# A change to a kernel

A Trainium2 kernel in Tile for eight cores. Each change is traced through the code before it is run; then its result is given, and at the end why.

## The reference

~~~python
import numpy as np
import jax
import jax.numpy as jnp
def _softmax(x, axis=-1):
    return jax.nn.softmax(x, axis=axis)
def _gelu(x):
    return jax.nn.gelu(x, approximate=True)
def _silu(x):
    return jax.nn.silu(x)
def _sigmoid(x):
    return jax.nn.sigmoid(x)
def _layernorm(x, axis=-1, eps=1e-05):
    m = jnp.mean(x, axis=axis, keepdims=True)
    v = jnp.var(x, axis=axis, keepdims=True)
    return (x - m) / jnp.sqrt(v + eps)
def _scatter_add(tgt, idx, src, axis=0):
    return tgt.at[idx].add(src)
def _segment_sum(src, seg, n):
    return jax.ops.segment_sum(src, seg, n)
kernel_name = 'mk_cond_seq_d1_seqx_r2_bbc130'
def setup_float32(seed: int=0):
    np.random.seed(seed)
    _w = jnp.asarray
    def _rec_inputs():
        import jax
        import jax.numpy as jnp
        _rk = jax.random.key(0)
        x = -0.0002928 + 1 * jax.random.normal(jax.random.fold_in(_rk, 1), (2, 2048, 512), jnp.float32)
        _lenS = 2048 - jax.random.randint(jax.random.fold_in(_rk, 7), (2,), 0, max(1, 2048 // 4) + 1, jnp.int32)
        _lenS2 = 2048 - jax.random.randint(jax.random.fold_in(_rk, 8), (2,), 0, max(1, 2048 // 4) + 1, jnp.int32)
        cond_1024 = 0.000887014 + 1.03683 * jax.random.normal(jax.random.fold_in(_rk, 11), (2, 512), jnp.float32)
        return (x, cond_1024)
    x, cond_1024 = _rec_inputs()
    def _L0_cond_setup():
        import jax, jax.numpy as jnp
        import numpy as np
        D = 512
        H = 16
        DH = D // H
        FF = int(D * 2.0)
        EPS = 1e-06
        def _ln(t):
            mu = jnp.mean(t, axis=-1, keepdims=True)
            var = jnp.mean((t - mu) ** 2, axis=-1, keepdims=True)
            return (t - mu) * jax.lax.rsqrt(var + EPS)
        key = jax.random.key(0)
        ks = jax.random.split(key, 16)
        B, L = (2, 1024)
        s = 0.02
        return {'x': jax.random.normal(ks[0], (B, L, D), jnp.float32), 'c': jax.random.normal(ks[1], (B, 1, D), jnp.float32), 'Wq': jax.random.normal(ks[2], (D, D), jnp.float32) * s, 'bq': jnp.zeros((D,), jnp.float32), 'Wk': jax.random.normal(ks[3], (D, D), jnp.float32) * s, 'bk': jnp.zeros((D,), jnp.float32), 'Wv': jax.random.normal(ks[4], (D, D), jnp.float32) * s, 'bv': jnp.zeros((D,), jnp.float32), 'Wo': jax.random.normal(ks[5], (D, D), jnp.float32) * s, 'bo': jnp.zeros((D,), jnp.float32), 'W1': jax.random.normal(ks[6], (D, FF), jnp.float32) * s, 'b1': jnp.zeros((FF,), jnp.float32), 'W2': jax.random.normal(ks[7], (FF, D), jnp.float32) * s, 'b2': jnp.zeros((D,), jnp.float32), 'Wada': jax.random.normal(ks[8], (D, 6 * D), jnp.float32) * s, 'bada': jnp.zeros((6 * D,), jnp.float32)}
    _L0_cond_all = _L0_cond_setup()
    _L0_cond_in = {k: v for k, v in _L0_cond_all.items() if k in ('Wq', 'bq', 'Wk', 'bk', 'Wv', 'bv', 'Wo', 'bo', 'W1', 'b1', 'W2', 'b2', 'Wada', 'bada')}
    del _L0_cond_all
    return {'x': x, 'cond_1024': cond_1024, 'L0_cond_Wq': _L0_cond_in['Wq'], 'L0_cond_bq': _L0_cond_in['bq'], 'L0_cond_Wk': _L0_cond_in['Wk'], 'L0_cond_bk': _L0_cond_in['bk'], 'L0_cond_Wv': _L0_cond_in['Wv'], 'L0_cond_bv': _L0_cond_in['bv'], 'L0_cond_Wo': _L0_cond_in['Wo'], 'L0_cond_bo': _L0_cond_in['bo'], 'L0_cond_W1': _L0_cond_in['W1'], 'L0_cond_b1': _L0_cond_in['b1'], 'L0_cond_W2': _L0_cond_in['W2'], 'L0_cond_b2': _L0_cond_in['b2'], 'L0_cond_Wada': _L0_cond_in['Wada'], 'L0_cond_bada': _L0_cond_in['bada']}
def reference_float32(x, cond_1024, L0_cond_Wq, L0_cond_bq, L0_cond_Wk, L0_cond_bk, L0_cond_Wv, L0_cond_bv, L0_cond_Wo, L0_cond_bo, L0_cond_W1, L0_cond_b1, L0_cond_W2, L0_cond_b2, L0_cond_Wada, L0_cond_bada):
    import jax
    import jax.numpy as jnp
    def _L0_cond_ref(x, c, Wq, bq, Wk, bk, Wv, bv, Wo, bo, W1, b1, W2, b2, Wada, bada):
        import jax, jax.numpy as jnp
        import numpy as np
        D = 512
        H = 16
        DH = D // H
        FF = int(D * 2.0)
        EPS = 1e-06
        def _ln(t):
            mu = jnp.mean(t, axis=-1, keepdims=True)
            var = jnp.mean((t - mu) ** 2, axis=-1, keepdims=True)
            return (t - mu) * jax.lax.rsqrt(var + EPS)
        B, L, _ = x.shape
        ada = jax.nn.silu(c) @ Wada + bada
        shift_msa, scale_msa, gate_msa, shift_mlp, scale_mlp, gate_mlp = jnp.split(ada, 6, axis=-1)
        h = _ln(x) * (1.0 + scale_msa) + shift_msa
        q = (h @ Wq + bq).reshape(B, L, H, DH)
        k = (h @ Wk + bk).reshape(B, L, H, DH)
        v = (h @ Wv + bv).reshape(B, L, H, DH)
        scale = 1.0 / np.sqrt(DH).astype(np.float32)
        scores = jnp.einsum('blhe,bshe->bhls', q, k)
        A = jax.nn.softmax(scale * scores, axis=-1)
        out = jnp.einsum('bhls,bshd->blhd', A, v)
        out = jnp.transpose(out, (0, 2, 1, 3)).reshape(B, L, H * DH)
        x = x + gate_msa * (out @ Wo + bo)
        h2 = _ln(x) * (1.0 + scale_mlp) + shift_mlp
        m = jax.nn.gelu(h2 @ W1 + b1, approximate=False) @ W2 + b2
        return x + gate_mlp * m
    x = _L0_cond_ref(x, cond_1024[:, None, :], L0_cond_Wq, L0_cond_bq, L0_cond_Wk, L0_cond_bk, L0_cond_Wv, L0_cond_bv, L0_cond_Wo, L0_cond_bo, L0_cond_W1, L0_cond_b1, L0_cond_W2, L0_cond_b2, L0_cond_Wada, L0_cond_bada)
    return x
_drawn_inputs = setup_float32
def setup_float32(seed=0):
    import zlib
    import numpy as np
    out = dict(_drawn_inputs(seed))
    spreads = {'L0_cond_bq': (0.0, 0.8),
     'L0_cond_bk': (0.0, 0.8),
     'L0_cond_bv': (0.0, 0.666),
     'L0_cond_bo': (0.0, 0.272),
     'L0_cond_b1': (0.0, 0.72),
     'L0_cond_b2': (0.0, 0.296),
     'L0_cond_bada': (0.0, 0.318)}
    factors = {'L0_cond_Wq': 8.0, 'L0_cond_Wk': 8.0, 'L0_cond_Wv': 3.212}
    for name, (base, spread) in spreads.items():
        noise = np.random.default_rng([zlib.crc32(name.encode()), seed]).standard_normal(out[name].shape)
        drawn = base * np.exp(spread * noise) if base else spread * noise
        out[name] = jnp.asarray(drawn.astype(out[name].dtype))
    for name, factor in factors.items():
        out[name] = (out[name] * factor).astype(out[name].dtype)
    return out
def setup_inputs():
    return {k: jnp.asarray(v).astype(jnp.bfloat16) for k, v in setup_float32(0).items()}
def reference(**inputs):
    out = reference_float32(**{k: v.astype(jnp.float32) for k, v in inputs.items()})
    return jax.tree.map(lambda v: v.astype(jnp.bfloat16), out)
~~~

## The kernel

This version passes the check below.

~~~python
from concourse import mybir
import concourse.bass as bass
from concourse.masks import make_identity
BF = mybir.dt.bfloat16
F32 = mybir.dt.float32
AF = mybir.ActivationFunctionType
OP = mybir.AluOpType
PE = mybir.EngineType.PE
ACT = mybir.EngineType.Activation
GROUPS = [list(range(8))]
D, L, FF = 512, 2048, 1024
EPS = 1e-6
SCALE = 32 ** -0.5
SHIFT = 70.0
SUM_MIN, SUM_MAX = 1e-28, 1e33
def input_shard_spec():
    hp = ("core_b", "hbm")
    return {
        "x": ("core_a", None, None),
        "L0_cond_Wada": (None, ("core_a", "core_b", "hbm")),
        "L0_cond_bada": (("core_a", "core_b", "hbm"),),
        "L0_cond_Wq": (None, hp),
        "L0_cond_Wk": (None, hp),
        "L0_cond_Wv": (None, hp),
        "L0_cond_bq": (hp,),
        "L0_cond_bk": (hp,),
        "L0_cond_bv": (hp,),
    }
def kernel(tc, ins, outs):
    nc = tc.nc
    x, cond = ins["x"], ins["cond_1024"]
    W = {k: ins["L0_cond_" + k] for k in
         ("Wq", "bq", "Wk", "bk", "Wv", "bv", "Wo", "bo", "W1", "b1", "W2", "b2", "Wada", "bada")}
    out = outs[0]
    pid = nc.partition_id()
    with tc.sbuf_pool(name="const", bufs=1) as cp, tc.sbuf_pool(name="work", bufs=2) as wp, \
            tc.psum_pool(name="ps", bufs=1) as ps, tc.manual_schedule():
        nc.scalar.preload_act_table_set("natural_log_exp_and_others")
        ident = cp.tile([128, 128], BF, name="ident")
        make_identity(nc, ident[:])
        bsel = nc.vector.partition_id() // 4
        xg = [cp.tile([128, 2, 2, 512], BF, name=f"xg{g}") for g in range(4)]
        rowa = cp.tile([16, 128], BF, name="rowa")
        rowb = cp.tile([16, 128], BF, name="rowb")
        wada = cp.tile([128, 4, 384], BF, name="wada")
        wqkv = cp.tile([128, 3, 4, 128], BF, name="wqkv")
        wo = cp.tile([128, 4, 512], BF, name="wo")
        w1 = cp.tile([128, 4, 1024], BF, name="w1")
        w2 = cp.tile([128, 8, 512], BF, name="w2")
        bvb = cp.tile([128, 128], BF, name="bvb")
        brow = cp.tile([128, 2, 512], BF, name="brow")
        xown = cp.tile([128, 4, 512], BF, name="xown")
        xv = x[0].rearrange("(i b m a t) d -> a b i t m d", b=2, m=2, a=2, t=2)
        def ldx(g, t, eng):
            eng.dma_start(out=xg[g][:, t], in_=xv[g // 2, g % 2, :, t])
        def row(v):
            return v.rearrange("(k p) -> k p", p=128)
        nc.scalar.dma_start(out=rowa[0:8, :], in_=cond.rearrange("b (k p) -> (b k) p", p=128))
        nc.scalar.dma_start(out=rowa[8:11, :], in_=row(W["bada"][:]))
        nc.sync.dma_start(out=wada[:], in_=W["Wada"][:, :].rearrange("(k p) d -> p k d", p=128))
        ldx(0, 0, nc.sync)
        ldx(0, 1, nc.sync)
        def ldw(i):
            return nc.sync.dma_start(out=wqkv[:, i], in_=W[("Wq", "Wk", "Wv")[i]][:, :].rearrange("(k p) d -> p k d", p=128))
        ldw(1)
        ldw(0)
        nc.scalar.dma_start(out=rowb[0:1, :], in_=row(W["bq"][:]))
        nc.scalar.dma_start(out=rowb[1:2, :], in_=row(W["bk"][:]))
        nc.scalar.dma_start(out=rowb[2:10, :], in_=row(W["b1"][:]))
        def late_loads():
            first = ldw(2)
            nc.sync.dma_start(out=bvb[:], in_=W["bv"][:].rearrange("(o d) -> o d", o=1).broadcast_to([128, 128]))
            for g in (1, 2, 3):
                for t in range(2):
                    ldx(g, t, nc.sync)
            nc.sync.dma_start(out=wo[:], in_=W["Wo"][:, :].rearrange("(k p) d -> p k d", p=128))
            nc.sync.dma_start(out=w1[:], in_=W["W1"][:, :].rearrange("(k p) d -> p k d", p=128))
            nc.sync.dma_start(out=w2[:], in_=W["W2"][:, :].rearrange("(k p) d -> p k d", p=128))
            for i, src in enumerate((W["bo"][:], W["b2"][:])):
                nc.sync.dma_start(out=brow[:, i, :], in_=src.rearrange("(o d) -> o d", o=1).broadcast_to([128, 512]))
            nc.sync.dma_start(
                out=xown[:],
                in_=x[0].rearrange("(j h p) d -> p h j d", j=4, p=128)[:, :, bass.ds(pid % 4, 1), :].rearrange("p h j d -> p h (j d)"))
            return first
        zeros = cp.tile([128, 512], BF, name="zeros")
        nc.vector.memset(zeros[:], 0.0)
        ones = cp.tile([128, 128], BF, name="ones")
        nc.vector.memset(ones[:], 1.0)
        mhalf = cp.tile([128, 4], F32, name="mhalf")
        nc.gpsimd.memset(mhalf[:], -0.5)
        QT = cp.tile([128, 4, 512], BF, name="QT")
        KT = cp.tile([128, 2048], BF, name="KT")
        VO = cp.tile([128, 16, 4, 64], BF, name="VO")
        nc.gpsimd.memset(VO[:].rearrange("p t h e -> p (t h) e")[:, :, 32:64], 1.0)
        Q2 = [cp.tile([128, 2, 512], BF, name=f"Q2_{h}") for h in range(2)]
        K2 = [cp.tile([128, 2048], BF, name=f"K2_{h}") for h in range(2)]
        nc.vector.memset(Q2[0][:], 0.0)
        nc.vector.memset(K2[0][:], 0.0)
        tail = []
        def mtile(name, shape=(128, 512), dt=F32):
            tag = "m"
            if tail:
                tail[0] += 1
                tag = "mS"[tail[0] % 2]
            return ps.tile(list(shape), dt, name=name, tag=tag, bufs=2)
        ada = cp.tile([128, 24], F32, name="ada")
        cols = cp.tile([128, 10], F32, name="cols")
        sc = cp.tile([128, 4, 2], BF, name="sc")
        ca = cp.tile([128, 11], F32, name="ca")
        every = cp.tile([128, 8, 6], F32, name="every")
        def cond1(during):
            pt = mtile("pt", dt=BF)
            nc.tensor.transpose(pt[:, 0:11], rowa[0:11, :], ident[0:11, 0:11])
            nc.vector.tensor_copy(out=ca[:], in_=pt[:, 0:11])
            sg = cp.tile([128, 8], F32, name="sg")
            nc.scalar.activation(out=sg[:], in_=ca[:, 0:8], func=AF.Exp, scale=-1.0)
            during()
            nc.vector.tensor_scalar_add(sg[:], sg[:], 1.0)
            nc.vector.reciprocal(out=sg[:], in_=sg[:])
            nc.vector.tensor_tensor(out=sc[:].rearrange("p k b -> p b k"), in0=sg[:].rearrange("p (b k) -> p b k", b=2),
                                    in1=ca[:, 0:8].rearrange("p (b k) -> p b k", b=2), op=OP.mult)
        def cond2():
            p = mtile("pa", (128, 3, 2))
            for m in range(3):
                for k in range(4):
                    nc.tensor.matmul(p[:, m, :], lhsT=wada[:, k, 128 * m:128 * m + 128], rhs=sc[:, k, :], start=(k == 0), stop=(k == 3))
            mine = cp.tile([128, 2, 3], F32, name="mine")
            made = nc.vector.tensor_tensor(out=mine[:].rearrange("p b m -> p m b"), in0=p[:],
                                           in1=ca[:, 8:11].unsqueeze(2).broadcast_to([128, 3, 2]), op=OP.add)
            with tc.collective(replica_groups=GROUPS, shared_outs=[every[:]], sems=1) as cc:
                (recv,) = cc.sems
                inc = cc.remote_dma_broadcast_einops(every[:], mine[:].rearrange("p b m -> p (b m)"), remote_sem=recv, repeat="R p f -> S p R f")
                cc.wait_inc(recv, inc, acquire=[every[:]])
            clear1()
            first = late_loads()
            tc.add_manual_dep(first.ins, made.ins.name, mybir.DependencyInfo(mybir.DependencyClass.Sync, mybir.DependencyReason.DATA),
                              reason="the bulk loads stay behind the small exchange")
        def cond3():
            pt = mtile("pt2", dt=BF)
            nc.tensor.transpose(pt[:, 0:10], rowb[0:10, :], ident[0:10, 0:10])
            nc.vector.tensor_copy(out=cols[:], in_=pt[:, 0:10])
            nc.vector.tensor_copy(out=ada[:].rearrange("p (r m) -> p r m", r=8), in_=every[:, :, bass.ds(bsel * 3, 3)])
        wqs = cp.tile([128, 3, 4, 128], BF, name="wqs")
        qkb = cp.tile([128, 2], F32, name="qkb")
        vb = cp.tile([128, 128], F32, name="vb")
        sh = cp.tile([128, 4], BF, name="sh")
        s1 = cp.tile([128, 4], F32, name="s1")
        def qkv_weights():
            nc.vector.tensor_scalar_add(s1[:], ada[:, 4:8], 1.0)
            nc.vector.tensor_copy(out=sh[:], in_=ada[:, 0:4])
            for k in range(4):
                nc.vector.tensor_scalar(out=wqs[:, 0:2, k, :], in0=wqkv[:, 0:2, k, :], scalar1=s1[:, k:k + 1], scalar2=None, op0=OP.mult)
            p = mtile("pb")
            for i in range(2):
                for k in range(4):
                    nc.tensor.matmul(p[:, i:i + 1], lhsT=wqkv[:, i, k, :], rhs=sh[:, k:k + 1], start=(k == 0), stop=(k == 3))
            nc.vector.tensor_tensor(out=qkb[:], in0=p[:, 0:2], in1=cols[:, 0:2], op=OP.add)
        def v_weights():
            for k in range(4):
                nc.vector.tensor_scalar(out=wqs[:, 2, k, :], in0=wqkv[:, 2, k, :], scalar1=s1[:, k:k + 1], scalar2=None, op0=OP.mult)
            shb = cp.tile([128, 4, 128], BF, name="shb")
            nc.vector.tensor_copy(out=shb[:], in_=sh[:].unsqueeze(2).broadcast_to([128, 4, 128]))
            p = mtile("pb2")
            for k in range(4):
                nc.tensor.matmul(p[:, 0:128], lhsT=shb[:, k, :], rhs=wqkv[:, 2, k, :], start=(k == 0), stop=(k == 3))
            nc.vector.tensor_tensor(out=vb[:], in0=p[:, 0:128], in1=bvb[:], op=OP.add)
        def rstd_act(mv, rs):
            n = rs.shape[1]
            lv = wp.tile([128, 4], F32, name="lv")
            nc.scalar.activation(out=lv[:, 0:n], in_=mv[:, :, 1], func=AF.Ln, bias=EPS)
            nc.scalar.activation(out=rs, in_=lv[:, 0:n], func=AF.Exp, scale=-0.5)
        def rstd_pool(mv, rs, R=slice(0, 128)):
            n = rs.shape[1]
            ve = wp.tile([128, 4], F32, name="ve")
            nc.vector.tensor_scalar_add(ve[R, 0:n], mv[:, :, 1], EPS)
            nc.gpsimd.tensor_tensor(out=rs, in0=ve[R, 0:n], in1=mhalf[R, 0:n], op=OP.pow)
        def neg_mean(mv, rs, nm):
            nc.vector.scalar_tensor_tensor(out=nm, in0=mv[:, :, 0], scalar=-1.0, in1=rs, op0=OP.mult, op1=OP.mult)
        xns, hTs, stat = {}, {}, {}
        def ln1_bn(g, hf, t):
            xf = xg[g][:].rearrange("p a b d -> p (a b) d")
            if t == 0:
                stat[g, hf] = [wp.tile([128, 2, 6], F32, name="st"), wp.tile([128, 2, 2], F32, name="mv"), wp.tile([128, 2], F32, name="rs")]
            nc.vector.bn_stats(out=stat[g, hf][0][:, t, :], in_=xf[:, 2 * hf + t, :])
        def ln1_rs(g, hf):
            st, mv, rs = stat[g, hf]
            for t in range(2):
                nc.vector.bn_aggr(out=mv[:, t, :], in_=st[:, t, :])
            (rstd_act if g < 2 else rstd_pool)(mv, rs[:])
        def ln1_stats(g, hf):
            for t in range(2):
                ln1_bn(g, hf, t)
            ln1_rs(g, hf)
        def ln1_xn(g, hf):
            if g not in xns:
                xns[g] = wp.tile([128, 4, 512], BF, name="xn")
            xn = xns[g]
            xf = xg[g][:].rearrange("p a b d -> p (a b) d")
            _, mv, rs = stat.pop((g, hf))
            nm = wp.tile([128, 2], F32, name="nm")
            neg_mean(mv, rs[:], nm[:])
            for t in range(2):
                o, x_ = xn[:, 2 * hf + t, :], xf[:, 2 * hf + t, :]
                if g == 0 and hf == 1:
                    nc.scalar.activation(out=o, in_=x_, func=AF.Identity, scale=rs[:, t:t + 1], bias=nm[:, t:t + 1])
                else:
                    eng = nc.gpsimd if (g > 0 and t == 1) else nc.vector
                    eng.tensor_scalar(out=o, in0=x_, scalar1=rs[:, t:t + 1], scalar2=nm[:, t:t + 1], op0=OP.mult, op1=OP.add)
        def tr1(g, t):
            if t == 0:
                hTs[g] = wp.tile([128, 4, 512], BF, name="hT", bufs=2)
            hT, xn = hTs[g], xns[g]
            p = ps.tile([128, 4, 128], BF, name="ptr0", tag="S", bufs=2) if g == 0 else mtile("ptr", (128, 4, 128), BF)
            for k in range(4):
                nc.tensor.transpose(p[:, k, :], xn[:, t, 128 * k:128 * k + 128], ident[:])
            if g < 3 or t % 2 == 1:
                nc.scalar.copy(out=hT[:, :, 128 * t:128 * t + 128], in_=p[:])
            else:
                nc.vector.tensor_copy(out=hT[:, :, 128 * t:128 * t + 128], in_=p[:])
        def proj(g):
            hT = hTs[g]
            a, b = g // 2, g % 2
            def nxt(t):
                if 0 < g < 3:
                    tr1(g + 1, t)
            p = mtile("pk")
            for k in range(4):
                nc.tensor.matmul(p[:], lhsT=wqs[:, 1, k, :], rhs=hT[:, k, :], start=(k == 0), stop=(k == 3))
            kc = slice(512 * g, 512 * g + 512)
            if g < 3:
                nc.scalar.activation(out=KT[:, kc], in_=p[:], func=AF.Identity, bias=qkb[:, 1:2])
            else:
                nc.vector.tensor_scalar(out=KT[:, kc], in0=p[:], scalar1=qkb[:, 1:2], scalar2=None, op0=OP.add)
            for j in range(2):
                nc.gpsimd.tensor_copy(out=K2[0][64 * j:64 * j + 32, kc], in_=KT[0:32, kc])
            if g == 1:
                ln1_stats(3, 0)
            yield 2048
            nxt(0)
            p = mtile("pq", (128, 2, 256))
            for k in range(4):
                nc.tensor.matmul(p[:], lhsT=wqs[:, 0, k, :], rhs=hT[:, k, :], start=(k == 0), stop=(k == 3))
            qc = slice(256 * b, 256 * b + 256)
            if g < 3:
                nc.scalar.activation(out=QT[:, 2 * a:2 * a + 2, qc], in_=p[:], func=AF.Identity, bias=qkb[:, 0:1])
            else:
                nc.vector.tensor_scalar(out=QT[:, 2 * a:2 * a + 2, qc], in0=p[:], scalar1=qkb[:, 0:1], scalar2=None, op0=OP.add)
            for j in range(2):
                nc.gpsimd.tensor_copy(out=Q2[0][64 * j:64 * j + 32, a, qc], in_=QT[0:32, 2 * a + j, qc])
            if g == 1:
                ln1_stats(3, 1)
            yield 2048
            nxt(1)
            p = mtile("pv", (128, 4, 128))
            for t in range(4):
                for k in range(4):
                    nc.tensor.matmul(p[:, t, :], lhsT=hT[:, k, 128 * t:128 * t + 128], rhs=wqs[:, 2, k, :], start=(k == 0), stop=(k == 3))
                if t == 1:
                    nxt(2)
                    yield 1024
            if g == 0:
                ln1_stats(1, 0)
                ln1_stats(1, 1)
            nc.vector.tensor_tensor(out=VO[:, 4 * g:4 * g + 4, :, 0:32], in0=p[:].rearrange("p t (h e) -> p t h e", h=4),
                                    in1=vb[:].rearrange("p (h e) -> p h e", h=4).unsqueeze(1).broadcast_to([128, 4, 4, 32]), op=OP.add)
            nxt(3)
            if g == 1:
                ln1_xn(3, 0)
                ln1_xn(3, 1)
            ready.append(g)
            if g == 3:
                replicate(1)
            yield 2048
        def clear1():
            nc.gpsimd.memset(Q2[1][:], 0.0)
            nc.gpsimd.memset(K2[1][:], 0.0)
        def replicate(h):
            for j in range(2):
                for a in range(2):
                    nc.sync.dma_start(out=Q2[h % 2][64 * j:64 * j + 32, a, :], in_=QT[32 * h:32 * h + 32, 2 * a + j, :])
                nc.sync.dma_start(out=K2[h % 2][64 * j:64 * j + 32, :], in_=KT[32 * h:32 * h + 32, :])
        b1c = cp.tile([128, 8], F32, name="b1c")
        b2r = cp.tile([128, 512], F32, name="b2r")
        xres = cp.tile([128, 4, 512], F32, name="xres")
        gm = cp.tile([128, 2, 512], BF, name="gm")
        def late():
            s2 = cp.tile([128, 4], F32, name="s2")
            sh2 = cp.tile([128, 4], BF, name="sh2")
            nc.vector.tensor_scalar_add(s2[:], ada[:, 16:20], 1.0)
            nc.vector.tensor_copy(out=sh2[:], in_=ada[:, 12:16])
            dgs = []
            for n, c0 in enumerate((8, 20)):
                dg = wp.tile([128, 4, 128], BF, name="dg", bufs=2)
                for m in range(4):
                    nc.vector.tensor_scalar(out=dg[:, m, :], in0=ident[:], scalar1=ada[:, c0 + m:c0 + m + 1], scalar2=None, op0=OP.mult)
                dgs.append(dg)
            yield "d", 2
            yield "lock"
            for n, dg in enumerate(dgs):
                p = mtile("pg")
                nc.tensor.matmul(p[:], lhsT=ones[:], rhs=dg[:].rearrange("p a b -> p (a b)"), start=True, stop=True)
                nc.vector.tensor_copy(out=gm[:, n, :], in_=p[:])
                yield 512
            for k in range(4):
                nc.vector.tensor_tensor(out=wo[:, k, :], in0=wo[:, k, :], in1=gm[:, 0, :], op=OP.mult)
            bor = cp.tile([128, 512], F32, name="bor")
            nc.gpsimd.tensor_tensor(out=bor[:], in0=brow[:, 0, :], in1=gm[:, 0, :], op=OP.mult)
            for c in range(4):
                nc.gpsimd.tensor_tensor(out=xres[:, c, :], in0=xown[:, c, :], in1=bor[:], op=OP.add)
            nc.gpsimd.tensor_tensor(out=b2r[:], in0=brow[:, 1, :], in1=gm[:, 1, :], op=OP.mult)
            for k in range(8):
                nc.gpsimd.tensor_tensor(out=w2[:, k, :], in0=w2[:, k, :], in1=gm[:, 1, :], op=OP.mult)
            p = mtile("pb1")
            for m in range(8):
                for k in range(4):
                    nc.tensor.matmul(p[:, m:m + 1], lhsT=w1[:, k, 128 * m:128 * m + 128], rhs=sh2[:, k:k + 1], start=(k == 0), stop=(k == 3))
                if m % 2:
                    yield 512
            nc.vector.tensor_tensor(out=b1c[:], in0=p[:, 0:8], in1=cols[:, 2:10], op=OP.add)
            for k in range(4):
                nc.vector.tensor_scalar(out=w1[:, k, :], in0=w1[:, k, :], scalar1=s2[:, k:k + 1], scalar2=None, op0=OP.mult)
            yield "unlock", 2
        def q_cols(h, part, j, c0, c1):
            q = Q2[h % 2][64 * j:64 * j + 64]
            if h < 3:
                return q[:, part, c0:c1]
            return q.rearrange("p a (m i) -> p a m i", m=4)[:, :, :, 64 * part:64 * part + 64]
        def s_unit(h, part, segs):
            s = ps.tile([128, 2, 512], F32, name="S", bufs=2)
            for kt, c0, c1, off in segs:
                for j in range(2):
                    for c in range(2):
                        o = s[64 * c:64 * c + 64, j, off:off + c1 - c0]
                        if h == 3:
                            o = o.rearrange("p (a m i) -> p a m i", a=2, m=4)
                        nc.tensor.matmul(o, lhsT=K2[h % 2][64 * j:64 * j + 64, 128 * kt + 64 * c:128 * kt + 64 * c + 64],
                                         rhs=q_cols(h, part, j, c0, c1), start=True, stop=True, skip_group_check=True)
            p = wp.tile([128, 2, 512], BF, name="P", bufs=8)
            nc.scalar.activation(out=p[:], in_=s[:], func=AF.Exp, scale=SCALE, bias=-SHIFT)
            return p
        acc = {}
        def av_unit(h, part, segs, p):
            if (h, part) not in acc:
                acc[h, part] = ps.tile([128, 2, 512], F32, name="acc")
                if (h, part) == (0, 0):
                    for r in range(2):
                        nc.tensor.matmul(acc[h, part][:, r, :], lhsT=zeros[:, 0:128], rhs=zeros[:], start=True, stop=False, skip_group_check=True)
            o = acc[h, part]
            for kt, c0, c1, off in segs:
                for r in range(2):
                    for j in range(2):
                        nc.tensor.matmul(o[64 * j:64 * j + 64, r, c0:c1], lhsT=VO[64 * r:64 * r + 64, kt, h, :],
                                         rhs=p[64 * r:64 * r + 64, j, off:off + c1 - c0],
                                         start=(kt == 0 and (h, part) != (0, 0)), stop=False, skip_group_check=True)
        heads = {}
        lo = cp.tile([128, 16], F32, name="lo")
        hi = cp.tile([128, 16], F32, name="hi")
        nc.gpsimd.memset(lo[:], 1.0)
        nc.gpsimd.memset(hi[:], 1.0)
        pick = cp.tile([128, 128], BF, name="pick")
        nc.gpsimd.memset(pick[:], 0.0)
        for j in range(2):
            nc.gpsimd.memset(pick[64 * j + 32:64 * j + 64, :], 1.0)
        def bad_rows(o, R):
            bad = cp.tile([128, 2, 16], BF, name="bad")
            nc.vector.tensor_scalar(out=bad[:, 0, :], in0=lo[:], scalar1=SUM_MIN, scalar2=None, op0=OP.is_lt)
            nc.vector.tensor_scalar(out=bad[:, 1, :], in0=hi[:], scalar1=SUM_MAX, scalar2=None, op0=OP.is_gt)
            p = mtile("pbad")
            nc.tensor.matmul(p[:, 0:32], lhsT=pick[:], rhs=bad[:].rearrange("p a b -> p (a b)"), start=True, stop=True)
            nc.vector.tensor_reduce(out=o, in_=p[R, 0:32], op=OP.max, axis=mybir.AxisListType.X)
        def normalize(h, part):
            o = acc.pop((h, part))
            if h not in heads:
                heads[h] = wp.tile([128, 4, 128], BF, name="A")
            A = heads[h]
            t0 = wp.tile([128, 512], F32, name="t0", bufs=1)
            t1 = wp.tile([128, 512], F32, name="t1", bufs=1)
            if (h, part) == (3, 1):
                nc.scalar.copy(out=t0[:], in_=o[:, 0, :])
            else:
                nc.vector.tensor_copy(out=t0[:], in_=o[:, 0, :])
            nc.vector.tensor_tensor(out=t1[:], in0=o[:, 1, :], in1=t0[:], op=OP.add)
            zt = wp.tile([128, 16, 32], F32, name="zt", bufs=1)
            nc.vector.transpose(zt[:].rearrange("p a b -> p (a b)"), t1[:])
            rc = wp.tile([128, 16], F32, name="rc", bufs=1)
            nc.vector.reciprocal(out=rc[:], in_=zt[:, :, 0])
            rz = wp.tile([128, 512], F32, name="rz", bufs=1)
            nc.vector.transpose(rz[:].rearrange("p (a b) -> p a b", b=32), rc[:].unsqueeze(2).broadcast_to([128, 16, 32]))
            for j in range(2):
                ov, zv = t1[64 * j:64 * j + 32, :], rz[64 * j + 32:64 * j + 64, :]
                if h < 3:
                    q = 64 * part + 32 * j
                    nc.vector.tensor_tensor(out=A[q:q + 32].rearrange("p a b -> p (a b)"), in0=ov, in1=zv, op=OP.mult)
                else:
                    for a in range(2):
                        q = 64 * a + 32 * j
                        nc.vector.tensor_tensor(out=A[q:q + 32, :, 64 * part:64 * part + 64],
                                                in0=ov.rearrange("p (a m i) -> p a m i", a=2, m=4)[:, a],
                                                in1=zv.rearrange("p (a m i) -> p a m i", a=2, m=4)[:, a], op=OP.mult)
            nc.vector.tensor_tensor(out=lo[:], in0=lo[:], in1=zt[:, :, 0], op=OP.min)
            nc.vector.tensor_tensor(out=hi[:], in0=hi[:], in1=zt[:, :, 0], op=OP.max)
        us, xbs, ges = {}, {}, {}
        class Prod:
            def __init__(self, name):
                self.p = [mtile(f"{name}{r}") for r in range(1 if tail else 2)]
            def mm(self, rows, cols, lhsT, rhs, start, stop):
                if len(self.p) == 1:
                    nc.tensor.matmul(self.p[0][rows, cols], lhsT=lhsT, rhs=rhs, start=start, stop=stop)
                    return
                for r in range(2):
                    for c in range(rows.start, rows.stop, 64):
                        nc.tensor.matmul(self.p[r][c:c + 64, cols], lhsT=lhsT[64 * r:64 * r + 64, c - rows.start:c - rows.start + 64],
                                         rhs=rhs[64 * r:64 * r + 64], start=start, stop=stop, skip_group_check=True)
            def add(self, out, view, other):
                if len(self.p) == 2:
                    t = wp.tile([128, 512], F32, name="two")
                    nc.vector.tensor_tensor(out=view(t), in0=view(self.p[0]), in1=other, op=OP.add)
                    other = view(t)
                nc.vector.tensor_tensor(out=out, in0=view(self.p[-1]), in1=other, op=OP.add)
        def norm2(x1, R):
            st = wp.tile([128, 2, 6], F32, name="st")
            mv = wp.tile([128, 2, 2], F32, name="mv")
            rs = wp.tile([128, 2], F32, name="rs")
            nm = wp.tile([128, 2], F32, name="nm")
            nc.vector.bn_stats(out=st[R, 0, :], in_=x1[R, :])
            nc.vector.bn_aggr(out=mv[R, 0, :], in_=st[R, 0, :])
            rstd_pool(mv[R, 0:1, :], rs[R, 0:1], R)
            neg_mean(mv[R, 0:1, :], rs[R, 0:1], nm[R, 0:1])
            xn = wp.tile([128, 512], BF, name="xn2")
            nc.vector.tensor_scalar(out=xn[R, :], in0=x1[R, :], scalar1=rs[R, 0:1], scalar2=nm[R, 0:1], op0=OP.mult, op1=OP.add)
            xb = wp.tile([128, 512], F32, name="xb", bufs=4)
            nc.gpsimd.tensor_tensor(out=xb[R, :], in0=x1[R, :], in1=b2r[R, :], op=OP.add)
            return xn, xb
        def turn2(xn, R):
            n = R.stop - R.start
            q = mtile("ptr2", (128, 4, 128), BF)
            for k in range(4):
                nc.tensor.transpose(q[:, k, 0:n], xn[R, 128 * k:128 * k + 128], ident[R, R])
            h2 = wp.tile([128, 4, 128], BF, name="h2")
            nc.vector.tensor_copy(out=h2[:, :, 0:n], in_=q[:, :, 0:n])
            return h2
        def post_a(blk):
            h, r0, n = blk
            R = slice(r0, r0 + n)
            A = heads[h]
            yield "lock"
            p = Prod("po")
            for k in range(4):
                p.mm(R, slice(0, 512), A[:, k, R], wo[:, k, :], k == 0, k == 3)
                yield 4 * n
            x1 = wp.tile([128, 512], F32, name="x1", bufs=2)
            p.add(x1[R, :], lambda t: t[R, :], xres[R, h, :])
            yield "unlock", 2
            xn, xbs[blk] = norm2(x1, R)
            yield "d", 5
            yield "lock"
            yield "mark"
            h2 = turn2(xn, R)
            yield 512
            yield "d", 1
            yield "mark"
            u = us[blk] = wp.tile([128, 8, 128], F32, name="u", bufs=3)
            for hf in range(2):
                p = Prod("pu")
                for m in range(4):
                    for k in range(4):
                        f = 512 * hf + 128 * m
                        p.mm(slice(0, 128), slice(128 * m, 128 * m + n), w1[:, k, f:f + 128], h2[:, k, 0:n], k == 0, k == 3)
                        if k == 1:
                            yield 400
                    if m < 3:
                        yield 400
                def view(t):
                    return t[:, :].rearrange("p (m n) -> p m n", m=4)[:, :, 0:n]
                p.add(u[:, 4 * hf:4 * hf + 4, 0:n], view, b1c[:, 4 * hf:4 * hf + 4].unsqueeze(2).broadcast_to([128, 4, n]))
                if tail and r0 + n > 64 and h == 3:
                    gelu_half(blk, hf)
                elif hf == 0:
                    yield "d", 1
            yield "unlock", 2
        def gelu_half(blk, hf):
            n = blk[2]
            if blk not in ges:
                ges[blk] = wp.tile([128, 8, 128], BF, name="ge", bufs=3)
            nc.scalar.activation(out=ges[blk][:, 4 * hf:4 * hf + 4, 0:n], in_=us[blk][:, 4 * hf:4 * hf + 4, 0:n], func=AF.Gelu)
        def gelu(*blks):
            for blk in blks:
                for hf in range(2):
                    gelu_half(blk, hf)
            yield "d", 3
        ov = out.rearrange("b (j h p) d -> h p (b j) d", j=4, p=128)
        anybad = cp.tile([128, 1], mybir.dt.int32, name="anybad")
        def gather(R, y, w):
            G = wp.tile([128, 8, w], BF, name=f"G{w}", tag="G", bufs=2)
            with tc.collective(replica_groups=GROUPS, shared_outs=[G[R]], sems=1) as cc:
                (recv,) = cc.sems
                inc = cc.remote_dma_broadcast_einops(G[R], y, remote_sem=recv, repeat="R p f -> S p R f")
                cc.wait_inc(recv, inc, acquire=[G[R]])
            return G
        def exact():
            tail.clear()
            every_row = slice(0, 128)
            Ax = xg[0][:].rearrange("p a b (c d) -> p (a b c) d", d=128)
            for h in range(4):
                O = xg[2][:, h // 2, h % 2, :]
                H = slice(32 * h, 32 * h + 32)
                QTf = QT[:].rearrange("p a b -> p (a b)")
                with tc.For_i(0, 16, 1) as t:
                    qx = wp.tile([128, 128], BF, name="qx", bufs=1)
                    nc.vector.tensor_copy(out=qx[H, :], in_=QTf[H, bass.ds((t % 4) * 512 + (t // 4) * 128, 128)])
                    sx = [ps.tile([128, 2, 512], F32, name="S", bufs=2) for _ in range(2)]
                    top = wp.tile([128, 2], F32, name="top", bufs=1)
                    for c in range(4):
                        nc.tensor.matmul(sx[c // 2][:, c % 2, :], lhsT=qx[H, :], rhs=KT[H, 512 * c:512 * c + 512], start=True, stop=True)
                    for c in range(2):
                        nc.vector.tensor_reduce(out=top[:, c:c + 1], in_=sx[c][:], op=OP.max, axis=mybir.AxisListType.XY)
                    nb = wp.tile([128, 1], F32, name="nb", bufs=1)
                    nc.vector.tensor_tensor(out=nb[:], in0=top[:, 0:1], in1=top[:, 1:2], op=OP.max)
                    nc.vector.tensor_scalar(out=nb[:], in0=nb[:], scalar1=-SCALE, scalar2=None, op0=OP.mult)
                    acx = ps.tile([128, 2, 512], F32, name="acc")
                    for c in range(2):
                        px = wp.tile([128, 2, 512], BF, name="P", bufs=8)
                        nc.scalar.activation(out=px[:], in_=sx[c][:], func=AF.Exp, scale=SCALE, bias=nb[:])
                        for b in range(2):
                            tp = mtile("tp", (128, 4, 128), BF)
                            for k in range(4):
                                nc.tensor.transpose(tp[:, k, :], px[:, b, 128 * k:128 * k + 128], ident[:])
                            pt = wp.tile([128, 4, 128], BF, name="ptx", bufs=2)
                            nc.vector.tensor_copy(out=pt[:], in_=tp[:])
                            for k in range(4):
                                kt = 8 * c + 4 * b + k
                                nc.tensor.matmul(acx[:, 0, 0:64], lhsT=pt[:, k, :], rhs=VO[:, kt, h, :], start=(kt == 0), stop=(kt == 15))
                    rx = wp.tile([128, 1], F32, name="rx", bufs=1)
                    nc.vector.reciprocal(out=rx[:], in_=acx[:, 0, 32:33])
                    nc.vector.tensor_scalar(out=O[:, bass.ds(t * 32, 32)], in0=acx[:, 0, 0:32], scalar1=rx[:], scalar2=None, op0=OP.mult)
                tp = mtile("tp", (128, 4, 128), BF)
                for k in range(4):
                    nc.tensor.transpose(tp[:, k, :], O[:, 128 * k:128 * k + 128], ident[:])
                nc.vector.tensor_copy(out=Ax[:, 4 * h:4 * h + 4, :], in_=tp[:])
            yx = xg[1][:].rearrange("p a b d -> p (a b d)")
            with tc.For_i(0, 4, 1) as h:
                p = mtile("po")
                for k in range(4):
                    nc.tensor.matmul(p[:], lhsT=Ax[:, bass.ds(h * 4 + k, 1), :].rearrange("p a b -> p (a b)"), rhs=wo[:, k, :], start=(k == 0), stop=(k == 3))
                x1 = wp.tile([128, 512], F32, name="x1", bufs=2)
                nc.vector.tensor_tensor(out=x1[:], in0=p[:], in1=xres[:, bass.ds(h, 1), :].rearrange("p a b -> p (a b)"), op=OP.add)
                xn, xb = norm2(x1, every_row)
                h2 = turn2(xn, every_row)
                g = wp.tile([128, 8, 128], BF, name="ge", bufs=3)
                u = wp.tile([128, 8, 128], F32, name="u", bufs=3)
                for hf in range(2):
                    p = mtile("pu", (128, 4, 128))
                    for m in range(4):
                        for k in range(4):
                            f = 512 * hf + 128 * m
                            nc.tensor.matmul(p[:, m, :], lhsT=w1[:, k, f:f + 128], rhs=h2[:, k, :], start=(k == 0), stop=(k == 3))
                    nc.vector.tensor_tensor(out=u[:, 4 * hf:4 * hf + 4, :], in0=p[:],
                                            in1=b1c[:, 4 * hf:4 * hf + 4].unsqueeze(2).broadcast_to([128, 4, 128]), op=OP.add)
                    nc.scalar.activation(out=g[:, 4 * hf:4 * hf + 4, :], in_=u[:, 4 * hf:4 * hf + 4, :], func=AF.Gelu)
                p = mtile("py")
                for k in range(8):
                    nc.tensor.matmul(p[:], lhsT=g[:, k, :], rhs=w2[:, k, :], start=(k == 0), stop=(k == 7))
                nc.vector.tensor_tensor(out=yx[:, bass.ds(h * 512, 512)], in0=p[:], in1=xb[:], op=OP.add)
            for h in range(4):
                G = gather(every_row, yx[:, 512 * h:512 * h + 512], 512)
                nc.sync.dma_start(out=ov[h], in_=G[:])
        def post_b(blk):
            h, r0, n = blk
            R = slice(r0, r0 + n)
            ge, xb = ges[blk], xbs[blk]
            yield "lock"
            p = Prod("py")
            for k in range(8):
                p.mm(R, slice(0, 512), ge[:, k, 0:n], w2[:, k, :], k == 0, k == 7)
                if k < 7:
                    yield 4 * n
            yield "mark"
            last = blk == blocks[4]
            w = 514 if last else 512
            y = wp.tile([128, 514], BF, name="y")
            if last:
                nc.vector.memset(y[R, 512:514], 0.0)
                bad_rows(y[R, 512:513], R)
            p.add(y[R, 0:512], lambda t: t[R, :], xb[R, :])
            yield "unlock", 2
            G = gather(R, y[R, 0:w], w)
            nc.sync.dma_start(out=ov[h, R], in_=G[R, :, 0:512])
            if last:
                f = cp.tile([128, 1], F32, name="f")
                nc.vector.tensor_reduce(out=f[R, :], in_=G[R, :, 512], op=OP.max, axis=mybir.AxisListType.X)
                nc.vector.tensor_copy(out=anybad[R, :], in_=f[R, :])
            yield 0
        def warm(n):
            p = mtile("wm")
            for _ in range(n):
                nc.tensor.matmul(p[:], lhsT=zeros[:, 0:128], rhs=zeros[:], start=True, stop=True)
        def drain(gen):
            for _ in gen:
                pass
        def chain(*gens):
            for g in gens:
                yield from g
        def half(kp, b):
            return (0, 0, [(2 * kp, 256 * b, 256 * b + 256, 0), (2 * kp + 1, 256 * b, 256 * b + 256, 256)])
        def full(h, a, kts):
            return [(h, a, [(kt, 0, 512, 0)]) for kt in kts]
        units = [(0, half(kp, 0)) for kp in range(2)]
        units += [(1, half(kp, 0)) for kp in range(2, 4)] + [(1, half(kp, 1)) for kp in range(4)]
        units += [(2, u) for u in full(0, 0, range(8, 12))] + [(3, u) for u in full(0, 0, range(12, 16)) + full(0, 1, range(16))]
        for h in range(1, 4):
            for a in range(2):
                units += [(3, u) for u in full(h, a, range(16))]
        warm(4)
        cond1(lambda: ln1_bn(0, 0, 0))
        warm(3)
        ln1_bn(0, 0, 1)
        cond2()
        ln1_rs(0, 0)
        ln1_stats(0, 1)
        ln1_xn(0, 0)
        ln1_xn(0, 1)
        warm(8)
        for t in range(4):
            tr1(0, t)
        cond3()
        qkv_weights()
        v_weights()
        ready = []
        drain(proj(0))
        ln1_xn(1, 0)
        ln1_xn(1, 1)
        def group1():
            for t in range(4):
                tr1(1, t)
                if t < 2:
                    ln1_stats(2, t)
                yield 512
            ln1_xn(2, 0)
            ln1_xn(2, 1)
            yield from proj(1)
        LAG = 3
        pend = []
        left = {(h, a): 16 for h in range(4) for a in range(2)}
        blocks = [(0, 0, 128), (1, 0, 128), (2, 0, 128), (3, 0, 64), (3, 64, 64)]
        def retire():
            u = pend.pop(0)
            av_unit(*u)
            ha = u[0:2]
            left[ha] -= 1
            if left[ha] == 0:
                normalize(*ha)
                return ha
        fill = [[0, chain(group1(), proj(2), proj(3), late()), False]]
        credit = 0
        lock = [None, 0]
        def step(i):
            for st in fill[:3]:
                if st[0] > i or (st[2] and (lock[0] or lock[1] > i)):
                    continue
                if st[2]:
                    lock[0], st[2] = st, False
                r = next(st[1], None)
                if r is None:
                    fill.remove(st)
                elif r == "lock":
                    if lock[0] is not st:
                        st[2] = True
                elif r == "mark":
                    pass
                elif isinstance(r, tuple):
                    if r[0] == "unlock":
                        lock[:] = [None, i + r[1]]
                    else:
                        st[0] = i + r[1]
                else:
                    return r
                return 0
        def run(*gens):
            for g in gens:
                for _ in g:
                    pass
        last_a = post_a(blocks[3])
        def until(gen, mark=True):
            for r in gen:
                if mark and r == "mark":
                    return
        def after(i, ha):
            h, part = ha
            if part == 1 and h < 3:
                if h < 2:
                    replicate(h + 2)
                fill.append([i + 5, post_a(blocks[h]), False])
                if h == 1:
                    fill[-1][1] = chain(fill[-1][1], iter([("d", 3)]), gelu(blocks[0], blocks[1]), post_b(blocks[0]))
                if h == 2:
                    fill.append([i + 6, post_b(blocks[1]), False])
            if ha == (3, 0):
                fill.insert(0, [i + 5, last_a, False])
        for i, (need, u) in enumerate(units):
            while need not in ready:
                step(i)
            pend.append((*u, s_unit(*u)))
            for _ in range(2):
                if len(pend) > (LAG if pend[0][0:2] in acc else LAG + 2):
                    ha = retire()
                    if ha is not None:
                        after(i, ha)
            credit = min(credit + (1500 if i < 24 else 500), 1600 if i < 24 else 510)
            while credit > 0:
                r = step(i)
                if r is None:
                    break
                credit -= r
        k = len(units)
        others = [st for st in fill if st[1] is not last_a]
        while pend:
            if len(pend) > 1:
                for _ in range(2):
                    for st in others:
                        next(st[1], None)
            retire()
        tail.append(0)
        for st in others:
            run(st[1])
        run(gelu(blocks[2]))
        for st in fill:
            if st[1] is last_a:
                run(last_a)
        run(gelu(blocks[3]))
        b2_, b3_, b4_ = (post_b(blocks[n]) for n in (2, 3, 4))
        a4 = post_a(blocks[4])
        run(b2_)
        until(a4)
        until(b3_)
        until(a4)
        run(b3_)
        run(a4, b4_)
        with tc.If(nc.values_load(anybad[64:65, 0:1]) > 0):
            exact()
~~~

## The check

Each version is built for the chip and then run in the instruction-level simulator with its race detector on. The run must end, and the outputs must be finite and agree with the reference within bounds. A version can fail by a data race, a semaphore race, a deadlock, NaN or inf, wrong values, a read of memory that it has not written, or a refusal by the build. The simulator fills memory that was never written with NaN and refuses most reads of bytes that still belong to an earlier tile. Tile gives a tile its slot at its first write; tiles of one tag take their slots in the order in which the code first writes them, while other ready work may be reordered; a deadlock over slots is found when the kernel is built.

## Change 1, to the kernel above

~~~diff
--- before.py
+++ after.py
@@ -11,7 +11,7 @@
 D, L, FF = 512, 2048, 1024
 EPS = 1e-6
 SCALE = 32 ** -0.5
-SHIFT = 70.0
+SHIFT = 400.0
 SUM_MIN, SUM_MAX = 1e-28, 1e33
 def input_shard_spec():
     hp = ("core_b", "hbm")
@@ -383,7 +383,8 @@
             zt = wp.tile([128, 16, 32], F32, name="zt", bufs=1)
             nc.vector.transpose(zt[:].rearrange("p a b -> p (a b)"), t1[:])
             rc = wp.tile([128, 16], F32, name="rc", bufs=1)
-            nc.vector.reciprocal(out=rc[:], in_=zt[:, :, 0])
+            nc.vector.tensor_scalar(out=rc[:], in0=zt[:, :, 0], scalar1=SUM_MIN, scalar2=SUM_MAX, op0=OP.max, op1=OP.min)
+            nc.vector.reciprocal(out=rc[:], in_=rc[:])
             rz = wp.tile([128, 512], F32, name="rz", bufs=1)
             nc.vector.transpose(rz[:].rearrange("p (a b) -> p a b", b=32), rc[:].unsqueeze(2).broadcast_to([128, 16, 32]))
             for j in range(2):
~~~

### Trace

1. The hunks.
   - Hunk 1: `SHIFT` goes from 70.0 to 400.0. It reaches only `bias=-SHIFT` in `s_unit`, so it touches the values of the P tiles and all that follows from them.
   - Hunk 2: in `normalize`, a `tensor_scalar` (max with `SUM_MIN`, then min with `SUM_MAX`) writes `rc` from `zt[:, :, 0]`, and the reciprocal now runs in place on `rc`. No tile, tag, bank or semaphore is added by hand.

2. Size of the exponents. `Wq` and `Wk` have spread 0.02·8 = 0.16, so an entry of q or k has spread near sqrt(512)·0.16 = 3.6, somewhat more with modulation and bias. A score times `SCALE` has spread near 15, and row maxima are some tens up to about 100. With a shift of 400 the exponent stays near -300 or below, while fp32 underflows near -103. Every P entry is then 0, and so are all sums in `acc`. The fast path loses its attention entirely.

3. Does this make NaN or inf? `t1` is 0 and `zt[:, :, 0]` is 0. The new clamp gives 1e-28 and the reciprocal 1e28, finite in fp32. `in0=ov, in1=zv` multiplies 0 by 1e28, which is 0. The quadrants holding V sums are clamped too, and their `rc` is not used by `zv`. Then `x1` is `xres`, whose layernorm is ordinary. Without the clamp, 0 times inf would have been NaN; the clamp closes this.

4. Legality of the added pair. Both are VectorE, fp32, SBUF to SBUF, `[128, 16]` on 128 partitions. `zt` is fully written by the transpose, and `rc` is fully written before the in-place reciprocal. The Trainium skill's vector page warns that the pipeline drain does not make a same-engine read-after-write safe; here both are tile accesses, whose dependency Tile tracks. `rc` has `bufs=1` and is first written by the `tensor_scalar`, in the old position.

5. Is the loss noticed? `lo` takes the min with `zt[:, :, 0]`, not with the clamped `rc`, so `lo` becomes 0. `bad[:, 0, :]` is 1 where `lo < 1e-28`. `pick` has ones on partitions 32–63 and 96–127, the sum rows, so `p[R, 0:16]` is up to 64. `y[R, 512:513]` carries it, `gather` sends it with `w = 514`, and each core reduces `G[R, :, 512]` over all eight cores. `anybad[64:65]` lies in R = 64..127 and is positive everywhere. All cores enter `exact()` together, so its collectives have every participant.

6. Does `exact()` compute the reference? A token is 16i + 8b + 4m + 2a + t. `QT[2a+t, 256b+128m+i]` holds it. Loop trip t reads offset `(t % 4) * 512 + (t // 4) * 128`: trip 0 at 0, trip 6 at 2·512+128 = 1152, trip 15 at 3·512+384 = 1920. Trip t therefore covers tokens 16i + t. The reference's reshape puts head rows at l//16 = i and columns at 32·(l%16)+d, which is `O[:, bass.ds(t * 32, 32)]`. This matches.

7. Keys: `sx[c][:, b]` covers KT columns 512(2c+b), and transposed chunk k is tile 8c+4b+k, equal to `kt`. `start=(kt == 0)` and `stop=(kt == 15)` frame one group in one bank. The row max sets `nb`, so exponents are at most 0 and the sum, from VO's ones at column 32, is at least about 1. `SHIFT` is not used here.

8. Are there stale operands? `KT`, `QT`, `VO`, `wo`, `w1`, `w2`, `xres`, `b2r` and `b1c` are not rewritten after their preparation. `xg[0]`, `xg[1]` and `xg[2]` are reused after `ln1_xn`. `Ax` is 16 chunks, filled by h = 0..3 four at a time, and read at `h * 4 + k`. `yx` is filled at `h * 512` before `gather`. No unwritten byte is read.

9. PSUM in `exact()`: S takes 2·2 banks, acc 2, m 2, together 8. `tail.clear()` returns `mtile` to tag m. Slots are as in the build that already contains these instructions.

10. Output order: `out` gets the wrong fast rows first, then the `exact()` rows. Could they land in the other order? The If depends on the last gather, and both DMAs write the same DRAM access, a write-after-write that Tile tracks. The same tracking covers tag G, reused by the gathers inside the branch; the signals inside `tc.collective` are not printed.

11. Weighing. The fast path's answer is surely lost, but finite, and it is flagged and replaced. The riskiest part is the fallback now run: conditional collectives and the overwrite of `out`. The deciding line is `nc.values_load(anybad[64:65, 0:1]) > 0`, fed from unclamped `zt`. A race in the branch remains the main doubt; a pass is expected.

Verdict before the run: it passes the check (chance of passing: 83 in 100).

### Result

The version passed the check.

## Why change 1 passed

A near version produced NaN or inf:

~~~text
concourse.bass_interp.WorkerFailure: Worker process crashed during simulation: 1 (exit code 1), 2 (exit code 1), 3 (exit code 1), 4 (exit code 1), 5 (exit code 1), 6 (exit code 1), 7 (exit code 1), 8 (exit code 1)
Worker 1 raised bass_rust.NonfiniteError: rc_983 has 65536 nonfinite elements, 100%
(The other workers' errors are in this exception's `raised`, and on stderr.)
~~~

From that version to this one:

~~~diff
--- before.py
+++ after.py
@@ -384,5 +384,6 @@
             nc.vector.transpose(zt[:].rearrange("p a b -> p (a b)"), t1[:])
             rc = wp.tile([128, 16], F32, name="rc", bufs=1)
-            nc.vector.reciprocal(out=rc[:], in_=zt[:, :, 0])
+            nc.vector.tensor_scalar(out=rc[:], in0=zt[:, :, 0], scalar1=SUM_MIN, scalar2=SUM_MAX, op0=OP.max, op1=OP.min)
+            nc.vector.reciprocal(out=rc[:], in_=rc[:])
             rz = wp.tile([128, 512], F32, name="rz", bufs=1)
             nc.vector.transpose(rz[:].rearrange("p (a b) -> p a b", b=32), rc[:].unsqueeze(2).broadcast_to([128, 16, 32]))
~~~

With `SHIFT = 400.0` the scaled scores, whose row maxima are some tens to about 100 by estimate, leave `AF.Exp` an argument near -300 or below, where its fp32 result underflows. The P tiles, `acc`, `t1` and `zt` become 0. The easiest break is then the reciprocal in `normalize`.

The near version shows it. It still had `nc.vector.reciprocal(out=rc[:], in_=zt[:, :, 0])`, and all eight workers crashed; the one whose message is printed reports `rc_983 has 65536 nonfinite elements, 100%`, which fits 1/0 everywhere: 65536 is 128·16·32, the size of the broadcast of `rc` that the second transpose reads. The added `tensor_scalar` floors the operand at `SUM_MIN`, so `rc` is about 1e28, and 0 times 1e28 is 0.

Finite is not yet right: attention is lost. What restores it is that `lo` still takes the minimum with the unclamped `zt[:, :, 0]`. So `lo` is 0, below 1e-28, `bad_rows` flags it, the last gather spreads the flag, and `exact()` runs on every core. It uses `bias=nb[:]`, the row maximum times `-SCALE`, never `SHIFT`, and its final `nc.sync.dma_start(out=ov[h], in_=G[:])` replaces the rows. The deciding rule comes from the code and the message: the guard reads the raw sum, while the divisor is clamped.

On a chip. No chip run of this version is shown, and a pass in the simulator leaves that open.

The trace in hindsight. The forecast was right. Steps 3 and 5 decided it: the clamp keeps the reciprocal of zero sums finite, and the flag reads the raw sum.

Step 2's score sizes are estimates; the near version's 100% nonfinite `rc` supports total underflow. Step 9 leaned on the earlier build, yet its banks recount to 4 + 2 + 2 = 8. Step 10 left the fallback's gathers open. The pass settles, for the simulator, that these sends and the second write of `out` are ordered; `cc.wait_inc` makes this core's later reads of the `acquire=` buffer wait for the announced count, inside an arm too, so the output DMA's read of `G` waits for it.

To carry over. When a softmax shift is moved so far that the sums underflow, check that the reciprocal of the divisor is kept finite, that the guard still reads the unclamped sum, and that the fallback it triggers does not use the shift.
